# A change to a kernel

A Trainium2 kernel in raw Bass. Each change is traced through the code before it is run; then its result is given, and at the end why.

## The inputs

From the reference program:

~~~python
kernel_name = 'mk_adj_seq_d2_adj_r2_1bf499'
~~~

The reference program's inputs, by name, type and shape:

~~~text
x: float32 [32, 256, 256]
adj: int32 [32, 256, 256]
L0_gnn_Wq: float32 [256, 256]
L0_gnn_Wk: float32 [256, 256]
L0_gnn_Wv: float32 [256, 256]
L0_gnn_Wo: float32 [256, 256]
L0_gnn_bo: float32 [256]
L0_gnn_gamma: float32 [256]
L0_gnn_beta: float32 [256]
L1_gnn_Wq: float32 [256, 256]
L1_gnn_Wk: float32 [256, 256]
L1_gnn_Wv: float32 [256, 256]
L1_gnn_Wo: float32 [256, 256]
L1_gnn_bo: float32 [256]
L1_gnn_gamma: float32 [256]
L1_gnn_beta: float32 [256]
~~~

## The kernel

This version passes the check below. Parts that the changes do not touch are left out, as marked.

~~~python
from contextlib import ExitStack
import concourse.bass as bass
from concourse import mybir
F32 = mybir.dt.float32
F32R = mybir.dt.float32r
BF16 = mybir.dt.bfloat16
I32 = mybir.dt.int32
ALU = mybir.AluOpType
ACT = mybir.ActivationFunctionType
P = 128
EPS = 1e-5
MASKED = 2.0 ** 127
LAYERS = 2
FACTORS = ("WqT", "WkT", "WvT", "Wo")
# ... lines 15 to 30 stand in the diff
    assert (LC, DC) == (2, 2)
# ... lines 32 to 48 stand in the diff
    def item(k, turn):
# ... lines 50 to 63 stand in the diff
        with eng.Fori(0, TURNS) as turn:
            for k in range(FIRST, FIRST + BODY):
                slot(k, turn)
        for k in range(FIRST + BODY * TURNS, ITEMS):
            slot(k, 0)
    with ExitStack() as ctx:
        def sb(name, shape, dt=F32):
            return ctx.enter_context(nc.sbuf_tensor(name, shape, dt))
        def bank(name):
            return ctx.enter_context(nc.psum_tensor(name, [P, 2, 256], F32))
        def sem(name):
            return ctx.enter_context(nc.semaphore(name))
        ident = sb("ident", [P, P])
        warm = sb("warm", [P, P])
        minus_half = sb("minus_half", [P, LC])
# ... lines 79 to 86 stand in the diff
        w_in = {(l, w): sb(f"w_{w}{l}", [P, DC, D]) for l in range(LAYERS) for w in FACTORS}
# ... lines 88 to 94 stand in the diff
        xt_mid = [sb(f"xt_mid{i}", [P, QUADS, P]) for i in range(2)]
# ... lines 96 to 103 stand in the diff
        pt_hi = sb("pt_hi", [P, LC, L], F32R)
        pt_lo = sb("pt_lo", [P, LC, L], F32R)
        x_bias = [sb(f"x_bias{i}", [P, LC, D]) for i in range(2)]
        y = [sb(f"y{i}", [P, LC, D]) for i in range(2)]
        centred = [sb(f"centred{i}", [P, LC, D]) for i in range(2)]
# ... lines 109 to 114 left out
        neg_mean = [sb(f"neg_mean{i}", [P, LC]) for i in range(2)]
        square_sum = [sb(f"square_sum{i}", [P, LC]) for i in range(2)]
        var_eps = [sb(f"var_eps{i}", [P, LC]) for i in range(2)]
        rstd = [sb(f"rstd{i}", [P, LC]) for i in range(2)]
        ps_xt, ps_h, ps_pt, ps_o = (bank(n) for n in ("ps_xt", "ps_h", "ps_pt", "ps_o"))
# ... lines 120 to 129 stand in the diff
        vo_loaded = [sem(f"vo_loaded{l}") for l in range(LAYERS)]
        vec_loaded = [sem(f"vec_loaded{l}") for l in range(LAYERS)]
        xt_loaded = [sem(f"xt_loaded{i}") for i in range(4)]
        x_loaded = [sem(f"x_loaded{i}") for i in range(4)]
        adj_loaded = [sem(f"adj_loaded{i}") for i in range(4)]
# ... lines 135 to 140 left out
        w_psum, w_hi_done, w_lo_done = (sem(n) for n in ("w_psum", "w_hi_done", "w_lo_done"))
        h_psum, pt_psum, o_psum = (sem(n) for n in ("h_psum", "pt_psum", "o_psum"))
        sv_psum = [sem(f"sv_psum{c}") for c in range(LC)]
        s_masked = [sem(f"s_masked{c}") for c in range(LC)]
        xt_hi_done, h_hi_done, v_hi_done, pt_hi_done = (
            sem(n) for n in ("xt_hi_done", "h_hi_done", "v_hi_done", "pt_hi_done"))
        xt_lo_done, h_lo_done, v_lo_done, pt_lo_done = (
            sem(n) for n in ("xt_lo_done", "h_lo_done", "v_lo_done", "pt_lo_done"))
        prob_done, inv_done, y_done, mean_done, square_done = (
            sem(n) for n in ("prob_done", "inv_done", "y_done", "mean_done", "square_done"))
        x_bias_done, centred_done, var_done, rstd_done, normal_done = (
            sem(n) for n in ("x_bias_done", "centred_done", "var_done", "rstd_done", "normal_done"))
        mask_done, xt_psum, mid_done, out_done = (sem(n) for n in ("mask_done", "xt_psum", "mid_done", "out_done"))
        last_done = sem("last_done")
        x_rows = x.rearrange("b (c p) d -> b p c d", p=P)
        xt_rows = x_t.rearrange("b (c p) l -> b p c l", p=P)
        adj_rows = adj.rearrange("b (c p) m -> b p c m", p=P)
        out_rows = out.rearrange("b (c p) d -> b p c d", p=P)
        def by_block(tile):
            return tile[:].rearrange("p f (c a j) -> p c f a j", c=LC, a=QUADS, j=QUAD)
        def of_blocks(tile):
            return tile[:].rearrange("p a (c f j) -> p c f a j", c=LC, f=DC, j=QUAD)
        def h_bank(k):
            if k == 0:
                return ps_sv[1][:, :, 0, :]
            return ps_xt[:] if k == 1 else ps_h[:]
        def o_bank(k):
            if k in IN_PLACE:
                return (ps_o, ps_xt)[k % 2]
            return ps_o
        def y_of(k, it):
            return o_bank(k) if k in IN_PLACE else y[it.n2]
        block = ctx.enter_context(nc.Block())
        @block.sync
        def _(sp):
            def load(dst, src, loaded):
                sp.dma_start(dst[:], src).then_inc(loaded, DMA)
            def load_weight(l, w, loaded):
                load(w_in[l, w], weights[l, w].rearrange("(c p) n -> p c n", p=P), loaded[l])
            def load_xt(b):
                load(xt_in[b], xt_rows[b], xt_loaded[b])
            def load_adj(b):
                load(adj_in[b], adj_rows[b], adj_loaded[b])
            def load_x(b):
                load(x_in[b], x_rows[b], x_loaded[b])
            def load_vectors(l):
                for tile, name in ((bo, "bo"), (gamma, "gamma"), (beta, "beta")):
                    load(tile[l], weights[l, name].partition_broadcast(P), vec_loaded[l])
# ... lines 189 to 203 left out
            load_adj(2)
            load_weight(1, "WvT", vo_loaded)
            load_weight(1, "Wo", vo_loaded)
            load_x(2)
            load_adj(3)
# ... lines 209 to 218 stand in the diff
                    load(adj_in[old.b4], adj_rows[old.b + 4], adj_loaded[old.b4])
                mid = item(k - 3, turn)
                if mid is not None and mid.layer == 0 and mid.turned:
                    sp.wait_ge(blocks_done, mid.b - (TURNED.start - 1))
                    sp.dma_start(bounce_in[mid.b2], blocks[mid.b2][:]).then_inc(bounced[mid.b2], DMA)
                if mid is not None and mid.layer == 1:
                    sp.wait_ge(out_done, mid.b + 1)
                    sp.dma_start(out_rows[mid.b], x_out[:]).then_inc(stored, DMA)
                if mid is not None and mid.layer == 0 and mid.turned:
                    sp.wait_ge(bounced[mid.b2], mid.due)
                    sp.dma_start(xt_mid[mid.b2][:], bounce_out[mid.b2]).then_inc(turned_loaded[mid.b2], DMA)
            run_slots(sp, slot)
            sp.wait_ge(out_done, B - 2)
            sp.dma_start(out_rows[B - 3], x_out[:]).then_inc(stored, DMA)
            for i, (b, tile) in enumerate(((B - 2, prior_out), (B - 1, last_out))):
                for c in range(LC):
                    sp.wait_ge(last_done, i * LC + c + 1)
                    sp.dma_start(out_rows[b][:, c, :], tile[:, c, :]).then_inc(stored, DMA)
            sp.wait_ge(stored, DMA * (B - 2 + 2 * LC))
        @block.tensor
        def _(pe):
            def transpose4(dst, src):
                for f in range(2):
                    for r in range(2):
                        last = nc.tensor.transpose(dst[:, f, r * P:(r + 1) * P], src[:, r, f * P:(f + 1) * P],
                                                   ident[:])
                return last
            def product(dst, lhs_hi, lhs_lo, rhs_hi, rhs_lo):
                for r in range(2):
                    last = half_product(dst[:, r, :], r, lhs_hi, lhs_lo, rhs_hi, rhs_lo)
                return last
            def half_product(dst, r, lhs_hi, lhs_lo, rhs_hi, rhs_lo):
                rows = slice(r * P, (r + 1) * P)
                terms = [(h, g, f) for f in range(2)
                         for h, g in ((lhs_lo, rhs_hi), (lhs_hi, rhs_lo), (lhs_hi, rhs_hi))]
                for i, (h, g, f) in enumerate(terms):
                    last = nc.tensor.matmul(dst, h[:, f, rows], g[:, f, :],
                                            start=(i == 0), stop=(i == len(terms) - 1))
                return last
            def transpose_last(c):
                pe.wait_ge(prob_done, ITEMS + c)
                for f in range(2):
                    last = nc.tensor.transpose(last_pt[c][:, f, c * P:(c + 1) * P], prob[:, c, f * P:(f + 1) * P],
                                               ident[:])
                last.then_inc(pt_psum, 1)
            def combine_weights(l, i):
                lhs, rhs, loaded = ("WkT", "WqT", qk_loaded) if i == 0 else ("WvT", "Wo", vo_loaded)
                pe.wait_ge(loaded[l], 2 * DMA)
                if (l, i) == (1, 0):
                    pe.wait_ge(h_lo_done, 2)
                if (l, i) == (1, 1):
                    pe.wait_ge(v_lo_done, 3)
                for r in range(2):
                    first_a = (l, i) == (0, 0)
                    for f in range(2):
                        last = nc.tensor.matmul(ps_a[r] if first_a else ps_w[l][i][:, r, :],
                                                w_in[l, lhs][:, f, r * P:(r + 1) * P],
                                                w_in[l, rhs][:, f, :], start=(f == 0), stop=(f == 1))
                    if first_a or r == 1:
                        last.then_inc(w_psum, 1)
            pe.wait_ge(warm_set, 1)
            for i in range(WARM_UP):
                nc.tensor.matmul(ps_xt[:, 0, 0:P], warm[:], warm[:], start=True, stop=True)
            combine_weights(0, 0)
            def project(it, k):
                if k == POS[1, 0]:
# ... lines 285 to 291 stand in the diff
                    pe.wait_ge(w_lo_done, f + 1)
                    for r in range(2):
                        for i, (a, xt) in enumerate(((a_lo, xt_hi), (a_hi, xt_lo), (a_hi, xt_hi))):
                            last = nc.tensor.matmul(h_bank(0)[:, r, :], a[0][:, f, r * P:(r + 1) * P], xt[0][:, f, :],
                                                    start=(f == 0 and i == 0), stop=(f == 1 and i == 2))
# ... lines 297 to 306 stand in the diff
                pe.wait_ge(h_lo_done, 1)
                first_half_rows(0, 0)
                first_half_rows(0, 1)
            def first_values():
                pe.wait_ge(w_lo_done, C_READY[0])
# ... lines 312 to 335 stand in the diff
                    wait_items(pe, prob_done, before)
# ... lines 337 to 354 stand in the diff
                    wait_items(pe, y_done, before, lag=1)
                    half_product(o_bank(k - 1)[:, 0, :], 0, pt_hi, pt_lo, v_hi[before.n2], v_lo[before.n2])
                    transpose_last(1)
                    half_product(o_bank(k - 1)[:, 1, :], 1, pt_hi, pt_lo, v_hi[before.n2],
                                 v_lo[before.n2]).then_inc(o_psum, 1)
                elif before is not None:
                    wait_items(pe, pt_lo_done, before)
                    wait_items(pe, v_lo_done, before)
                    if k - 1 == IN_PLACE.start:
                        wait_items(pe, xt_lo_done, item(POS[1, TURNED.start - 1], 0))
                    if IN_PLACE.start + 2 < k <= IN_PLACE.stop + 1:
                        wait_items(pe, centred_done, before, lag=2)
                        wait_items(pe, square_done, before, lag=2)
                    else:
                        wait_items(pe, y_done, before, lag=1)
                    product(o_bank(k - 1), pt_hi, pt_lo, v_hi[before.n2], v_lo[before.n2]).then_inc(o_psum, 1)
# ... lines 371 to 375 left out
            end = item(LAST, 0)
            pe.wait_ge(v_lo_done, ITEMS)
            for c in range(LC):
                pe.wait_ge(pt_lo_done, ITEMS + c)
                half_product(last_o[c], c, last_pt_hi, last_pt_lo, v_hi[end.n2], v_lo[end.n2]).then_inc(o_psum, 1)
        @block.scalar
        def _(act):
            def split_first_a(r):
                act.wait_ge(w_psum, r + 1)
                nc.scalar.activation(a_hi[0][:, r, :], ps_a[r], ACT.Copy, scale=SCALE).then_inc(w_hi_done, 1)
            def split_a():
                act.wait_ge(w_psum, 4)
# ... lines 388 to 406 stand in the diff
                    act.wait_ge(xt_psum, it.b + 1 if it.b < TURNED.start else it.b + 1 - len(TURNED))
                    src = ps_xt
# ... lines 409 to 417 stand in the diff
            def normalise(it, added):
                wait_items(act, rstd_done, it)
                wait_items(act, centred_done, it)
                act.wait_ge(mid_done if added.layer == 0 else out_done, added.b + 1)
                for c in range(LC):
                    last = nc.scalar.activation(normal[it.n2][:, c, :], centred[it.n2][:, c, :], ACT.Identity,
                                                scale=rstd[it.n2][:, c:c + 1])
                last.then_inc(normal_done, 1)
            def high_half_of_last(c):
                act.wait_ge(pt_psum, ITEMS + c)
# ... lines 428 to 453 stand in the diff
                                                bias=neg_max[it.n2][:, c:c + 1],
                                                accum_out=row_sum[it.n2][:, c:c + 1])
                    if c == LC - 1 or k == LAST:
                        last.then_inc(prob_done, 1)
                    if k == LAST and c == 1:
# ... lines 459 to 464 stand in the diff
                    normalise(old, added)
            split_first_a(0)
            high_half_of_x(item(0, 0))
            split_first_a(1)
            high_half_of_x(item(1, 0))
            high_half_of_h(item(0, 0), 0)
            split_c(0)
            run_slots(act, slot)
            prior, end = item(LAST - 1, 0), item(LAST, 0)
            wait_items(act, mean_done, prior)
            square_rows(prior, LAST - 1, 0)
            square_rows(prior, LAST - 1, 1).then_inc(square_done, 1)
            act.wait_ge(mean_done, ITEMS)
            square_rows(end, LAST, 0)
            act.wait_ge(mean_done, ITEMS + 1)
            square_rows(end, LAST, 1).then_inc(square_done, 1)
        @block.vector
        def _(dve):
# ... lines 483 to 485 left out
            def split_first_a(r):
                dve.wait_ge(w_hi_done, r + 1)
                nc.vector.scalar_tensor_tensor(a_lo[0][:, r, :], ps_a[r], SCALE, a_hi[0][:, r, :].bitcast(F32),
                                               ALU.mult, ALU.subtract).then_inc(w_lo_done, 1)
            def split_a():
                dve.wait_ge(w_hi_done, A_READY[1])
                nc.vector.scalar_tensor_tensor(a_lo[1][:], ps_w[1][0], SCALE, a_hi[1][:].bitcast(F32),
# ... lines 493 to 515 stand in the diff
                    dve.wait_ge(gamma_done, ORDER[k][0] + 1)
                wait_items(dve, square_done if k in IN_PLACE else mean_done, it)
                for c in range(LC):
                    last = nc.vector.scalar_tensor_tensor(centred[it.n2][:, c, :], y_of(k, it)[:, c, :],
                                                          neg_mean[it.n2][:, c:c + 1], gamma[it.layer][:],
                                                          ALU.add, ALU.mult)
                last.then_inc(centred_done, 1)
            def finish(it, dst):
                wait_items(dve, rstd_done, it)
                wait_items(dve, centred_done, it)
# ... lines 526 to 528 left out
            def mask_scores(it, before, c):
                if it is not None:
                    wait_items(dve, sv_psum[c], it)
                    dve.wait_ge(mask_done, it.b + 1)
                if before is not None:
                    last = nc.vector.reciprocal(row_inv[before.n2][:, c:c + 1], row_sum[before.n2][:, c:c + 1])
                    if c == LC - 1:
                        last.then_inc(inv_done, 1)
                if it is not None:
                    nc.vector.tensor_tensor_reduce(out=ps_sv[it.n2][:, c, 0, :], in0=ps_sv[it.n2][:, c, 0, :],
                                                   in1=mask[it.mask][:, c, :], scale=1.0, scalar=3.0e38,
                                                   op0=ALU.add, op1=ALU.min,
                                                   accum_out=neg_max[it.n2][:, c:c + 1]).then_inc(s_masked[c], 1)
            def residual(it, k):
                wait_items(dve, square_done, it, lag=2)
                wait_items(dve, inv_done, it)
                wait_items(dve, o_psum, it)
                wait_items(dve, x_bias_done, it)
                for c in range(LC):
                    last = nc.vector.scalar_tensor_tensor(y_of(k, it)[:, c, :], o_bank(k)[:, c, :],
                                                          row_inv[it.n2][:, c:c + 1], x_bias[it.n2][:, c, :],
                                                          ALU.mult, ALU.add, accum_out=y_sum[it.n2][:, c:c + 1])
                last.then_inc(y_done, 1)
# ... lines 552 to 555 left out
                return nc.vector.tensor_scalar(neg_mean[it.n2][:, c:c + 1], y_sum[it.n2][:, c:c + 1],
                                               -1.0 / D, None, ALU.mult)
            def low_half_of_last(c):
                rows = slice(c * P, (c + 1) * P)
                dve.wait_ge(pt_hi_done, ITEMS + c)
# ... lines 561 to 585 stand in the diff
                if k == 2:
# ... lines 587 to 595 stand in the diff
                    if ORDER[k - 3][1] >= TURNED.start + 2:
                        wait_items(dve, xt_lo_done, item(POS[1, ORDER[k - 3][1] - 2], turn))
                    nc.vector.transpose(blocks[mid.b2][:].rearrange("p b (q j) -> p q b j", j=QUAD),
                                        x_mid[mid.b4][:].rearrange("p c (f i b) -> p (c f) b i", f=DC, b=QUADS, i=QUAD)
                                        ).then_inc(blocks_done, 1)
            def make_mask(it):
                dve.wait_ge(adj_loaded[it.b4], it.round * DMA + DMA)
                nc.vector.tensor_scalar(mask[it.mask][:], adj_in[it.b4][:], 0.0, MASKED, ALU.is_equal,
                                        ALU.mult).then_inc(mask_done, 1)
            first = item(0, 0)
            split_first_a(0)
            low_half(first, xt_hi_done, xt_lo[0][:], xt_in[0][:], xt_hi[0][:], xt_lo_done)
            split_first_a(1)
            low_half_of_h(first, 0)
            split_c(0)
            make_mask(first)
            run_slots(dve, slot)
            low_half_of_last(1)
            prior, end = item(LAST - 1, 0), item(LAST, 0)
            residual(prior, LAST - 1)
            for c in range(LC):
                last = nc.vector.reciprocal(row_inv[end.n2][:, c:c + 1], row_sum[end.n2][:, c:c + 1])
            last.then_inc(inv_done, 1)
            wait_items(dve, square_done, end, lag=2)
            wait_items(dve, inv_done, end)
            wait_items(dve, x_bias_done, end)
            for c in range(LC):
                dve.wait_ge(o_psum, ITEMS + c)
# ... lines 624 to 626 left out
                dve.wait_ge(y_done, ITEMS + c)
                mean_of(end, c).then_inc(mean_done, 1)
            centre(prior, LAST - 1)
            dve.wait_ge(mean_done, ITEMS + 1)
            centre(end, LAST)
            finish(prior, prior_out)
            dve.wait_ge(out_done, B - 2)
            finish(end, last_out)
        @block.gpsimd
        def _(pool):
# ... lines 637 to 641 left out
                pool.wait_ge(vec_loaded[l], 3 * DMA)
                nc.gpsimd.tensor_scalar(gamma[l][:], gamma[l][:], ROOT_D, 0.0, ALU.mult,
                                        ALU.add).then_inc(gamma_done, 1)
            def per_row(tile):
                return tile[:].unsqueeze(1).to_broadcast([P, LC, D])
# ... lines 647 to 657 stand in the diff
            def add_beta(it, k, turn):
                wait_items(pool, normal_done, it)
                if it.layer == 0:
                    if ORDER[k][1] >= 4:
                        wait_items(pool, xt_lo_done, item(POS[1, ORDER[k][1] - 4], turn))
                    nc.gpsimd.tensor_tensor(x_mid[it.b4][:], normal[it.n2][:], per_row(beta[0]),
                                            ALU.add).then_inc(mid_done, 1)
                else:
                    if not isinstance(it.b, int) or it.b > 0:
                        pool.wait_ge(stored, it.b * DMA)
                    nc.gpsimd.tensor_tensor(x_out[:], normal[it.n2][:], per_row(beta[1]),
                                            ALU.add).then_inc(out_done, 1)
            def bias_of_x(it, k):
                if it.layer == 0:
                    pool.wait_ge(x_loaded[it.b4], it.round * DMA + DMA)
                else:
                    pool.wait_ge(mid_done, it.b + 1)
                wait_items(pool, y_done, it, lag=2)
                src = x_in[it.b4] if it.layer == 0 else x_mid[it.b4]
                nc.gpsimd.tensor_tensor(x_bias[it.n2][:], src[:], per_row(bo[it.layer]),
                                        ALU.add).then_inc(x_bias_done, 1)
            def deviation(it):
                wait_items(pool, square_done, it)
                nc.gpsimd.tensor_tensor(var_eps[it.n2][:], square_sum[it.n2][:], d_eps[:], ALU.add).then_inc(var_done, 1)
                wait_items(pool, var_done, it)
# ... lines 683 to 702 stand in the diff
                    nc.gpsimd.tensor_tensor(normal[old.n2][:], centred[old.n2][:],
                                            rstd[old.n2][:].unsqueeze(2).to_broadcast([P, LC, D]),
                                            ALU.mult).then_inc(normal_done, 1)
# ... lines 706 to 712 stand in the diff
            run_slots(pool, slot)
            add_beta(item(LAST - 2, 0), LAST - 2, 0)
            deviation(item(LAST - 1, 0))
            deviation(item(LAST, 0))
_VECTORS = ("bo", "gamma", "beta")
def kernel(**inputs):
# ... lines 719 to 731 left out
    for l in range(LAYERS):
        for w in FACTORS:
            a = inputs[f"L{l}_gnn_{w[:2]}"]
            weights[l, w] = dram_in(f"L{l}_{w}", _np.transpose(a) if w.endswith("T") else a)
        for w in _VECTORS:
            weights[l, w] = dram_in(f"L{l}_{w}", inputs[f"L{l}_gnn_{w}"])
# ... lines 738 to 741 left out
~~~

## The check

Each version is built for the chip and then run in the instruction-level simulator with its race detector on. The run must end, and the outputs must be finite and agree with the reference within bounds. A version can fail by a data race, a semaphore race, a deadlock, NaN or inf, wrong values, a read of memory that it has not written, or a refusal by the build. The simulator fills memory that was never written with NaN and refuses most reads of bytes that still belong to an earlier tile.

## Change 1, to the kernel above

~~~diff
--- before.py
+++ after.py
@@ -15,16 +15,16 @@
 WARM_UP = 7
 DMA = 16
 class Item:
-    def __init__(self, layer, n, b, n2, n4, b4, round, mask, turned, b2, due):
+    def __init__(self, layer, n, b, n2, n8, b4, round, mask, turned, b2, due):
         self.layer, self.n, self.b = layer, n, b
         self.turned, self.b2, self.due = turned, b2, due
-        self.n2, self.n4, self.b4, self.round = n2, n4, b4, round
+        self.n2, self.n8, self.b4, self.round = n2, n8, b4, round
         self.mask = mask
 def item_order(graphs):
-    order = [(0, b) for b in range(5)] + [(1, 0), (1, 1)]
-    for b in range(5, graphs - 1):
-        order += [(0, b), (1, b - 3)]
-    return order[:-1] + [(0, graphs - 1)] + [(1, b) for b in range(graphs - 5, graphs)]
+    order = [(0, b) for b in range(6)] + [(1, 0), (1, 1)]
+    for b in range(6, graphs, 2):
+        order += [(0, b), (0, b + 1), (1, b - 4), (1, b - 3)]
+    return order + [(1, b) for b in range(graphs - 4, graphs)]
 def gnn_two_layers(nc, x, x_t, adj, weights, out):
     B, L, D = x.shape
     LC, DC = L // P, D // P
@@ -32,17 +32,16 @@
     ORDER = item_order(B)
     ITEMS = len(ORDER)
     POS = {pair: k for k, pair in enumerate(ORDER)}
-    FIRST, BODY = 10, 8
+    FIRST, BODY = 13, 16
     TURNS = (ITEMS - FIRST - 9) // BODY
     assert all(ORDER[k + BODY * t] == (ORDER[k][0], ORDER[k][1] + BODY // 2 * t)
-               for k in range(FIRST - 4, FIRST + BODY + 2) for t in range(TURNS))
-    SPARE, SPARE_MASK = (0, B - 5), 4
+               for k in range(FIRST - 4, FIRST + BODY + 4) for t in range(TURNS))
     LAST = ITEMS - 1
+    PAIRED = range(8, 60)
     QUADS, QUAD = 4, 32
-    TURNED = range(2, B - 3)
-    IN_PLACE = range(5, 56)
-    ON_SCALAR = [*IN_PLACE, *range(ITEMS - 5, ITEMS - 2)]
-    EARLY = POS[0, B - 2]
+    TURNED = range(4, B - 2)
+    IN_PLACE = range(7, 58)
+    ON_SCALAR = range(7, ITEMS - 2)
     UNTURNED = [k for k, (layer, b) in enumerate(ORDER) if layer == 1 and b not in TURNED]
     SCALE = -1.0 / float(D) ** 0.5
     ROOT_D = float(D) ** 0.5
@@ -50,14 +49,28 @@
         if not 0 <= k < ITEMS:
             return None
         layer, b = ORDER[k]
-        return Item(layer, n=turn * BODY + k, b=turn * (BODY // 2) + b, n2=k % 2, n4=k % 4, b4=b % 4,
-                    round=turn + b // 4, mask=SPARE_MASK if b in SPARE and isinstance(turn, int) else b % 4,
+        return Item(layer, n=turn * BODY + k, b=turn * (BODY // 2) + b, n2=k % 2, n8=k % 8, b4=b % 4,
+                    round=turn * 2 + b // 4, mask=b % 8,
                     turned=b in TURNED, b2=(b - TURNED.start) % 2,
                     due=turn * (BODY // 4 * DMA) + ((b - TURNED.start) // 2 + 1) * DMA)
     def wait_items(eng, sem, it, lag=0):
         if isinstance(it.n, int) and it.n - lag + 1 <= 0:
             return
         eng.wait_ge(sem, it.n + (1 - lag))
+    def next_x(k):
+        if k < 5:
+            return [k + 2]
+        if k in (5, 6):
+            return [k + 2, 8] if k == 5 else [9, 10]
+        if k + 4 in PAIRED:
+            return [k + 4]
+        return [k + 2] if PAIRED.stop <= k + 2 < ITEMS else []
+    def next_h(k):
+        if k + 2 in PAIRED:
+            return k + 2
+        return k + 1 if k < PAIRED.start - 1 or PAIRED.stop <= k + 1 < ITEMS else None
+    def h_ready(k):
+        return 2 - k % 2 if k in PAIRED else 1
     def run_slots(eng, slot):
         for k in range(FIRST):
             slot(k, 0)
@@ -79,8 +92,9 @@
         d_eps = sb("d_eps", [P, LC])
         a_hi = [sb(f"a_hi{l}", [P, DC, D], F32R) for l in range(LAYERS)]
         a_lo = [sb(f"a_lo{l}", [P, DC, D], F32R) for l in range(LAYERS)]
-        hc_hi = [[sb(f"hc_hi{l}{i}", [P, DC, 2, L], F32R) for i in range(2)] for l in range(LAYERS)]
-        hc_lo = [[sb(f"hc_lo{l}{i}", [P, DC, 2, L], F32R) for i in range(2)] for l in range(LAYERS)]
+        hc_hi = [sb(f"hc_hi{l}", [P, DC, 3, L], F32R) for l in range(LAYERS)]
+        hc_lo = [sb(f"hc_lo{l}", [P, DC, 3, L], F32R) for l in range(LAYERS)]
+        H_AND_C = (slice(0, 3, 2), slice(1, 3, 1))
         bo = [sb(f"bo{l}", [P, D]) for l in range(LAYERS)]
         gamma = [sb(f"gamma{l}", [P, D]) for l in range(LAYERS)]
         beta = [sb(f"beta{l}", [P, D]) for l in range(LAYERS)]
@@ -88,7 +102,7 @@
         xt_in = [sb(f"xt_in{i}", [P, DC, L]) for i in range(4)]
         x_in = [sb(f"x_in{i}", [P, LC, D]) for i in range(4)]
         adj_in = [sb(f"adj_in{i}", [P, LC, L], I32) for i in range(4)]
-        mask = [sb(f"mask{i}", [P, LC, L], BF16) for i in range(5)]
+        mask = [sb(f"mask{i}", [P, LC, L], BF16) for i in range(8)]
         x_mid = [sb(f"x_mid{i}", [P, LC, D]) for i in range(4)]
         x_out = sb("x_out", [P, LC, D])
         blocks = [sb(f"blocks{i}", [P, QUADS, P]) for i in range(2)]
@@ -96,8 +110,8 @@
         bounce = [nc.dram_tensor(f"bounce{i}", [QUADS, QUAD, QUADS, P], F32, kind="Internal").ap() for i in range(2)]
         bounce_in = [t.rearrange("a i b e -> (a i) b e") for t in bounce]
         bounce_out = [t.rearrange("a i b e -> (i b) a e") for t in bounce]
-        xt_hi = [sb(f"xt_hi{i}", [P, DC, L], F32R) for i in range(4)]
-        xt_lo = [sb(f"xt_lo{i}", [P, DC, L], F32R) for i in range(4)]
+        xt_hi_all, xt_lo_all = sb("xt_hi", [P, 8, DC, L], F32R), sb("xt_lo", [P, 8, DC, L], F32R)
+        xt_hi, xt_lo = ([t[:, i] for i in range(8)] for t in (xt_hi_all, xt_lo_all))
         v_hi = [sb(f"v_hi{i}", [P, LC, D], F32R) for i in range(2)]
         v_lo = [sb(f"v_lo{i}", [P, LC, D], F32R) for i in range(2)]
         prob = sb("prob", [P, LC, L])
@@ -120,10 +134,10 @@
         ps_sv = [ctx.enter_context(nc.psum_tensor(f"ps_sv{i}", [P, LC, 2, L], F32)) for i in range(2)]
         ps_a = [ps_o[:, 0, :], ps_h[:, 0, :]]
         ps_w = [[None, ps_pt[:]], [ps_xt[:], ps_sv[0][:, 0]]]
-        A_READY, C_READY, COPIED = (2, 5), (3, 6), (4, 7)
+        A_READY, C_READY = (2, 4), (3, 5)
         last_out = normal[LAST % 2]
         prior_out = square[(LAST - 1) % 2]
-        last_pt_hi, last_pt_lo = xt_hi[(LAST - 1) % 4], xt_lo[(LAST - 1) % 4]
+        last_pt_hi, last_pt_lo = xt_hi[(LAST - 1) % 8], xt_lo[(LAST - 1) % 8]
         last_pt = [ps_xt, ps_pt]
         last_o = [ps_h[:, 0, :], ps_sv[(LAST - 1) % 2][:, 0, 0, :]]
         qk_loaded = [sem(f"qk_loaded{l}") for l in range(LAYERS)]
@@ -209,10 +223,11 @@
             load_x(3)
             load_vectors(1)
             def slot(k, turn):
-                old = item(k - 2, turn)
+                it, old = item(k, turn), item(k - 2, turn)
+                if it.layer == 0 and ORDER[k][1] + 4 < B:
+                    wait_items(sp, xt_lo_done, it)
+                    load(xt_in[it.b4], xt_rows[it.b + 4], xt_loaded[it.b4])
                 if old is not None and old.layer == 0 and ORDER[k - 2][1] + 4 < B:
-                    wait_items(sp, xt_lo_done, old)
-                    load(xt_in[old.b4], xt_rows[old.b + 4], xt_loaded[old.b4])
                     wait_items(sp, x_bias_done, old)
                     load(x_in[old.b4], x_rows[old.b + 4], x_loaded[old.b4])
                     sp.wait_ge(mask_done, old.b + 1)
@@ -285,7 +300,25 @@
                     pe.wait_ge(w_lo_done, A_READY[1])
                 wait_items(pe, xt_lo_done, it)
                 wait_items(pe, h_lo_done, it, lag=2 if k in (1, 2) else 1)
-                product(h_bank(k), a_hi[it.layer], a_lo[it.layer], xt_hi[it.n4], xt_lo[it.n4]).then_inc(h_psum, 1)
+                product(h_bank(k), a_hi[it.layer], a_lo[it.layer], xt_hi[it.n8], xt_lo[it.n8]).then_inc(h_psum, 1)
+            def project_pair(it, r):
+                wait_items(pe, xt_lo_done, it, lag=r - 1)
+                wait_items(pe, h_lo_done, it, lag=1)
+                rows, first = slice(r * P, (r + 1) * P), it.n8 - r
+                terms = [(a, xt, f) for f in range(DC)
+                         for a, xt in ((a_lo, xt_hi_all), (a_hi, xt_lo_all), (a_hi, xt_hi_all))]
+                for i, (a, xt, f) in enumerate(terms):
+                    last = nc.tensor.matmul(ps_h[:], a[it.layer][:, f, rows], xt[:, first:first + 2, f, :],
+                                            start=(i == 0), stop=(i == len(terms) - 1))
+                last.then_inc(h_psum, 1)
+            def project_next(k, turn):
+                n = next_h(k)
+                if n is None:
+                    return
+                if n in PAIRED:
+                    project_pair(item(n, turn), n % 2)
+                else:
+                    project(item(n, turn), n)
             def first_project():
                 pe.wait_ge(xt_lo_done, 1)
                 for f in range(2):
@@ -297,10 +330,10 @@
                 last.then_inc(h_psum, 1)
             def first_half_rows(side, c):
                 rows = slice(c * P, (c + 1) * P)
-                hi, lo = hc_hi[0][0], hc_lo[0][0]
+                hi, lo = hc_hi[0], hc_lo[0]
                 terms = [(u, w, f) for f in range(DC) for u, w in ((xt_lo, hi), (xt_hi, lo), (xt_hi, hi))]
                 for i, (u, w, f) in enumerate(terms):
-                    last = nc.tensor.matmul(ps_sv[0][:, c, side, :], u[0][:, f, rows], w[:, f, side, :],
+                    last = nc.tensor.matmul(ps_sv[0][:, c, side, :], u[0][:, f, rows], w[:, f, 2 * side, :],
                                             start=(i == 0), stop=(i == len(terms) - 1))
                 return last
             def first_scores():
@@ -312,24 +345,30 @@
                 first_half_rows(1, 0).then_inc(sv_psum[0], 1)
                 first_half_rows(1, 1).then_inc(sv_psum[1], 1)
             def scores_and_values(it, k):
-                if k == 1:
-                    pe.wait_ge(w_lo_done, COPIED[0])
-                elif k == 4:
+                if k == 4:
                     pe.wait_ge(w_lo_done, C_READY[1])
-                wait_items(pe, h_lo_done, it)
+                wait_items(pe, h_lo_done, it, lag=1 - h_ready(k))
                 wait_items(pe, v_lo_done, it, lag=2)
-                xh, xl, hh, hl = xt_hi[it.n4], xt_lo[it.n4], hc_hi[it.layer][it.n2], hc_lo[it.layer][it.n2]
+                xh, xl, hh, hl = xt_hi[it.n8], xt_lo[it.n8], hc_hi[it.layer], hc_lo[it.layer]
                 for c in range(LC):
                     rows = slice(c * P, (c + 1) * P)
                     terms = [(u, w, f) for f in range(DC) for u, w in ((xl, hh), (xh, hl), (xh, hh))]
                     for i, (u, w, f) in enumerate(terms):
-                        last = nc.tensor.matmul(ps_sv[it.n2][:, c, :, :], u[:, f, rows], w[:, f, :, :],
+                        last = nc.tensor.matmul(ps_sv[it.n2][:, c, :, :], u[:, f, rows], w[:, f, H_AND_C[it.n2], :],
                                                 start=(i == 0), stop=(i == len(terms) - 1))
                     last.then_inc(sv_psum[c], 1)
+            def transpose_mid(later, n):
+                wait_items(pe, xt_lo_done, later, lag=1)
+                if n == UNTURNED[0]:
+                    pe.wait_ge(w_lo_done, A_READY[1])
+                if n == UNTURNED[TURNED.start]:
+                    pe.wait_ge(centred_done, IN_PLACE.stop)
+                    pe.wait_ge(square_done, IN_PLACE.stop)
+                pe.wait_ge(mid_done, later.b + 1)
+                transpose4(ps_xt, x_mid[later.b4]).then_inc(xt_psum, 1)
             def slot(k, turn):
-                it, before, after, later = (item(k + d, turn) for d in (0, -1, 1, 2))
-                if after is not None:
-                    project(after, k + 1)
+                it, before = item(k, turn), item(k - 1, turn)
+                project_next(k, turn)
                 if k == 1:
                     combine_weights(1, 0)
                 if before is not None:
@@ -337,18 +376,15 @@
                     transpose4(ps_pt, prob).then_inc(pt_psum, 1)
                 if k == 3:
                     combine_weights(1, 1)
-                if later is not None and later.layer == 1 and not later.turned:
-                    if k + 2 == POS[1, 0]:
-                        pe.wait_ge(w_lo_done, A_READY[1])
-                    if k + 2 == UNTURNED[TURNED.start]:
-                        pe.wait_ge(centred_done, IN_PLACE.stop)
-                        pe.wait_ge(square_done, IN_PLACE.stop)
-                    pe.wait_ge(mid_done, later.b + 1)
-                    transpose4(ps_xt, x_mid[later.b4]).then_inc(xt_psum, 1)
+                for n in next_x(k):
+                    if n in UNTURNED:
+                        transpose_mid(item(n, turn), n)
                 if k > 0:
                     scores_and_values(it, k)
                 else:
                     first_values()
+                if k == PAIRED.start - 2:
+                    project_pair(item(PAIRED.start, 0), 0)
                 if k == LAST:
                     transpose_last(0)
                     wait_items(pe, pt_lo_done, before)
@@ -388,19 +424,15 @@
                 nc.scalar.activation(a_hi[1][:], ps_w[1][0], ACT.Copy, scale=SCALE).then_inc(w_hi_done, 1)
             def split_c(l):
                 act.wait_ge(w_psum, 2 * l + 3)
-                nc.scalar.activation(hc_hi[l][0][:, :, 1, :], ps_w[l][1], ACT.Copy).then_inc(w_hi_done, 1)
-            def copy_c(l):
-                act.wait_ge(w_hi_done, C_READY[l])
-                nc.scalar.activation(hc_hi[l][1][:, :, 1, :], hc_hi[l][0][:, :, 1, :].bitcast(F32),
-                                     ACT.Copy).then_inc(w_hi_done, 1)
+                nc.scalar.activation(hc_hi[l][:, :, 2, :], ps_w[l][1], ACT.Copy).then_inc(w_hi_done, 1)
             def high_half(it, psum_ready, dst, src, done):
                 wait_items(act, psum_ready, it)
                 nc.scalar.activation(dst, src, ACT.Copy).then_inc(done, 1)
             def high_half_of_x(it):
-                wait_items(act, sv_psum[1], it, lag=4)
+                wait_items(act, sv_psum[1], it, lag=8)
                 if it.layer == 1 and it.turned:
                     act.wait_ge(turned_loaded[it.b2], it.due)
-                    nc.scalar.activation(by_block(xt_hi[it.n4]), of_blocks(xt_mid[it.b2]),
+                    nc.scalar.activation(by_block(xt_hi[it.n8]), of_blocks(xt_mid[it.b2]),
                                          ACT.Copy).then_inc(xt_hi_done, 1)
                     return
                 if it.layer == 1:
@@ -409,9 +441,12 @@
                 else:
                     act.wait_ge(xt_loaded[it.b4], it.round * DMA + DMA)
                     src = xt_in[it.b4]
-                nc.scalar.activation(xt_hi[it.n4][:], src[:], ACT.Copy).then_inc(xt_hi_done, 1)
+                nc.scalar.activation(xt_hi[it.n8][:], src[:], ACT.Copy).then_inc(xt_hi_done, 1)
             def high_half_of_h(it, k):
-                high_half(it, h_psum, hc_hi[it.layer][it.n2][:, :, 0, :], h_bank(k)[:], h_hi_done)
+                if k in PAIRED:
+                    high_half(it, h_psum, hc_hi[it.layer][:, it.n2, 0:2, :], ps_h[:], h_hi_done)
+                else:
+                    high_half(it, h_psum, hc_hi[it.layer][:, :, it.n2, :], h_bank(k)[:], h_hi_done)
             def square_rows(it, k, c):
                 return nc.scalar.activation(square[it.n2][:, c, :], y_of(k, it)[:, c, :], ACT.Square,
                                             bias=neg_mean[it.n2][:, c:c + 1], accum_out=square_sum[it.n2][:, c:c + 1])
@@ -428,26 +463,25 @@
                 nc.scalar.activation(last_pt_hi[:, :, c * P:(c + 1) * P], last_pt[c][:, :, c * P:(c + 1) * P],
                                      ACT.Copy).then_inc(pt_hi_done, 1)
             def slot(k, turn):
-                it, before, after, later, old, added = (item(k + d, turn) for d in (0, -1, 1, 2, -2, -4))
-                if later is not None and (later.layer == 0 or later.turned and k >= EARLY):
-                    high_half_of_x(later)
-                if after is not None:
-                    high_half_of_h(after, k + 1)
-                if k == 0:
-                    copy_c(0)
+                it, before, old, added = (item(k + d, turn) for d in (0, -1, -2, -4))
+                for n in next_x(k):
+                    if ORDER[n][0] == 0 and k != PAIRED.start - 3:
+                        high_half_of_x(item(n, turn))
+                if next_h(k) is not None:
+                    high_half_of_h(item(next_h(k), turn), next_h(k))
                 if before is not None:
                     high_half(before, pt_psum, pt_hi[:], ps_pt[:], pt_hi_done)
                 if old is not None:
                     wait_items(act, mean_done, old)
                     square_rows(old, k - 2, 0)
                     square_rows(old, k - 2, 1).then_inc(square_done, 1)
-                if later is not None and later.layer == 1 and not (later.turned and k >= EARLY):
-                    high_half_of_x(later)
+                for n in next_x(k):
+                    if ORDER[n][0] == 1 or k == PAIRED.start - 3:
+                        high_half_of_x(item(n, turn))
                 if k == 2:
                     split_a()
                 if k == 3:
                     split_c(1)
-                    copy_c(1)
                 for c in range(LC):
                     wait_items(act, s_masked[c], it)
                     last = nc.scalar.activation(prob[:, c, :], ps_sv[it.n2][:, c, 0, :], ACT.Exp, scale=-1.0,
@@ -459,6 +493,8 @@
                         high_half_of_last(0)
                     last = nc.scalar.activation(v_hi[it.n2][:, c, :], ps_sv[it.n2][:, c, 1, :], ACT.Copy)
                 last.then_inc(v_hi_done, 1)
+                if k == PAIRED.start - 2:
+                    high_half_of_h(item(PAIRED.start, 0), PAIRED.start)
                 if k == LAST:
                     high_half_of_last(1)
                 if k - 2 in ON_SCALAR:
@@ -493,23 +529,20 @@
                                                ALU.mult, ALU.subtract).then_inc(w_lo_done, 1)
             def split_c(l):
                 dve.wait_ge(w_hi_done, C_READY[l])
-                nc.vector.tensor_tensor(hc_lo[l][0][:, :, 1, :], ps_w[l][1],
-                                        hc_hi[l][0][:, :, 1, :].bitcast(F32), ALU.subtract).then_inc(w_lo_done, 1)
-            def copy_c(l):
-                dve.wait_ge(w_lo_done, C_READY[l])
-                dve.wait_ge(w_hi_done, COPIED[l])
-                nc.vector.tensor_copy(hc_lo[l][1][:, :, 1, :],
-                                      hc_lo[l][0][:, :, 1, :].bitcast(F32)).then_inc(w_lo_done, 1)
+                nc.vector.tensor_tensor(hc_lo[l][:, :, 2, :], ps_w[l][1],
+                                        hc_hi[l][:, :, 2, :].bitcast(F32), ALU.subtract).then_inc(w_lo_done, 1)
             def low_half(it, hi_done, dst, src, hi, done):
                 wait_items(dve, hi_done, it)
                 nc.vector.tensor_tensor(dst, src, hi.bitcast(F32), ALU.subtract).then_inc(done, 1)
             def low_half_of_h(it, k):
-                low_half(it, h_hi_done, hc_lo[it.layer][it.n2][:, :, 0, :], h_bank(k)[:],
-                         hc_hi[it.layer][it.n2][:, :, 0, :], h_lo_done)
+                if k in PAIRED:
+                    low_half(it, h_hi_done, hc_lo[it.layer][:, it.n2, 0:2, :], ps_h[:],
+                             hc_hi[it.layer][:, it.n2, 0:2, :], h_lo_done)
+                else:
+                    low_half(it, h_hi_done, hc_lo[it.layer][:, :, it.n2, :], h_bank(k)[:],
+                             hc_hi[it.layer][:, :, it.n2, :], h_lo_done)
             def low_half_of_pt(it):
                 low_half(it, pt_hi_done, pt_lo[:], ps_pt[:], pt_hi[:], pt_lo_done)
-            def urgent(k):
-                return k < ITEMS and ORDER[k][0] == 0 and POS[1, ORDER[k][1]] - k == 5
             def centre(it, k):
                 wait_items(dve, normal_done, it, lag=2)
                 if k in (0, POS[1, 0]):
@@ -561,25 +594,23 @@
                 nc.vector.tensor_tensor(last_pt_lo[:, :, rows], last_pt[c][:, :, rows],
                                         last_pt_hi[:, :, rows].bitcast(F32), ALU.subtract).then_inc(pt_lo_done, 1)
             def slot(k, turn):
-                it, before, after, later, old = (item(k + d, turn) for d in (0, -1, 1, 2, -2))
+                it, before, old = (item(k + d, turn) for d in (0, -1, -2))
                 if old is not None:
                     residual(old, k - 2)
-                if after is not None:
-                    low_half_of_h(after, k + 1)
-                if k == 0:
-                    copy_c(0)
+                if next_h(k) is not None:
+                    low_half_of_h(item(next_h(k), turn), next_h(k))
                 if before is not None:
                     low_half_of_pt(before)
-                if old is not None and urgent(k - 2):
-                    centre(old, k - 2)
-                if it.layer == 0 and k > 0:
+                if it.layer == 0 and k > 0 and not (k in PAIRED and k % 2 == 0):
                     make_mask(it)
                 mask_scores(it, before, 0)
-                if later is not None and later.layer == 1 and not later.turned:
-                    wait_items(dve, xt_lo_done, later, lag=1)
-                    low_half(later, xt_hi_done, xt_lo[later.n4][:], ps_xt[:], xt_hi[later.n4][:], xt_lo_done)
+                for n in next_x(k):
+                    if n in UNTURNED:
+                        later = item(n, turn)
+                        wait_items(dve, xt_lo_done, later, lag=1)
+                        low_half(later, xt_hi_done, xt_lo[later.n8][:], ps_xt[:], xt_hi[later.n8][:], xt_lo_done)
                 mask_scores(it, before, 1)
-                if old is not None and not urgent(k - 2):
+                if old is not None:
                     centre(old, k - 2)
                 if k == LAST:
                     low_half_of_last(0)
@@ -587,9 +618,11 @@
                     split_a()
                 if k == 3:
                     split_c(1)
-                    copy_c(1)
-                if it is not None:
-                    low_half(it, v_hi_done, v_lo[it.n2][:], ps_sv[it.n2][:, :, 1, :], v_hi[it.n2][:], v_lo_done)
+                low_half(it, v_hi_done, v_lo[it.n2][:], ps_sv[it.n2][:, :, 1, :], v_hi[it.n2][:], v_lo_done)
+                if k == PAIRED.start - 2:
+                    low_half_of_h(item(PAIRED.start, 0), PAIRED.start)
+                if k % 2 == 0 and k + 2 in PAIRED and ORDER[k + 2][0] == 0:
+                    make_mask(item(k + 2, turn))
                 mid = item(k - 3, turn)
                 if mid is not None and mid.layer == 0 and mid.turned:
                     dve.wait_ge(mid_done, mid.b + 1)
@@ -647,11 +680,15 @@
             def low_half_of_x(it):
                 wait_items(pool, xt_hi_done, it)
                 if it.layer == 1:
-                    nc.gpsimd.tensor_tensor(by_block(xt_lo[it.n4]), of_blocks(xt_mid[it.b2]),
-                                            by_block(xt_hi[it.n4]).bitcast(F32), ALU.subtract).then_inc(xt_lo_done, 1)
+                    nc.gpsimd.tensor_tensor(by_block(xt_lo[it.n8]), of_blocks(xt_mid[it.b2]),
+                                            by_block(xt_hi[it.n8]).bitcast(F32), ALU.subtract).then_inc(xt_lo_done, 1)
                     return
-                nc.gpsimd.tensor_tensor(xt_lo[it.n4][:], xt_in[it.b4][:], xt_hi[it.n4][:].bitcast(F32),
+                nc.gpsimd.tensor_tensor(xt_lo[it.n8][:], xt_in[it.b4][:], xt_hi[it.n8][:].bitcast(F32),
                                         ALU.subtract).then_inc(xt_lo_done, 1)
+            def low_half_of_next_x(n, turn):
+                if n - 1 in UNTURNED:
+                    wait_items(pool, xt_lo_done, item(n, turn), lag=1)
+                low_half_of_x(item(n, turn))
             wait_items(pool, xt_lo_done, item(1, 0), lag=1)
             low_half_of_x(item(1, 0))
             pool.wait_ge(consts_done, 2)
@@ -683,20 +720,20 @@
                 nc.gpsimd.tensor_tensor(rstd[it.n2][:], var_eps[it.n2][:], minus_half[:],
                                         ALU.pow).then_inc(rstd_done, 1)
             def slot(k, turn):
-                it, later, old, mid = (item(k + d, turn) for d in (0, 2, -2, -3))
+                it, old, mid = (item(k + d, turn) for d in (0, -2, -3))
+                bias_first = k in (POS[1, 0], POS[1, 1], LAST)
                 if k - 3 in ON_SCALAR:
                     add_beta(mid, k - 3, turn)
-                if k == LAST:
+                if bias_first:
                     bias_of_x(it, k)
-                early = later is not None and (later.layer == 0 or later.turned and k >= EARLY)
-                if early:
-                    if k + 1 in UNTURNED:
-                        wait_items(pool, xt_lo_done, later, lag=1)
-                    low_half_of_x(later)
+                for n in next_x(k):
+                    if ORDER[n][0] == 0 and k != PAIRED.start - 3:
+                        low_half_of_next_x(n, turn)
                 if old is not None:
                     deviation(old)
-                if later is not None and later.turned and not early:
-                    low_half_of_x(later)
+                for n in next_x(k):
+                    if ORDER[n][0] == 1 and n not in UNTURNED or ORDER[n][0] == 0 and k == PAIRED.start - 3:
+                        low_half_of_next_x(n, turn)
                 if old is not None and k - 2 not in ON_SCALAR:
                     wait_items(pool, rstd_done, old)
                     wait_items(pool, centred_done, old)
@@ -706,7 +743,7 @@
                     add_beta(old, k - 2, turn)
                 if k == 0:
                     scale_gamma(0)
-                if k < LAST:
+                if not bias_first:
                     bias_of_x(it, k)
                 if k == 3:
                     scale_gamma(1)
~~~

### Trace

1. Hunks in diff order.
 - Item, order: `n4` becomes `n8`; graphs go two of layer 0, then two of layer 1.
 - Constants: FIRST 13, BODY 16, `PAIRED = range(8, 60)`, TURNED, IN_PLACE, ON_SCALAR.
 - `item`, `next_x`, `next_h`, `h_ready`: mask index b%8, round steps by 2, lookahead tables.
 - SBUF: `hc_hi`/`hc_lo` become one tile per layer with 3 columns of blocks; masks 8; xt halves 8 slots in one tile each.
 - A_READY, C_READY renumbered; `last_pt_hi`/`last_pt_lo` index %8.
 - SP slot: xt reload moves to the item itself.
 - PE: `project_pair`, `project_next`, `transpose_mid`, an extra `project_pair` at k = 6; `H_AND_C` slices.
 - ACT, DVE, Pool: `copy_c` removed; loops over `next_x`, h through `next_h`, an extra h call at k = 6, mask and bias order changed.

2. Order and assert. The literals 58 and 60 suggest B = 32, so ITEMS = 64. ORDER is (0,0)..(0,5) at k = 0..5, (1,0),(1,1) at 6,7, groups of four from k = 8 to 59, then (1,28)..(1,31) at 60..63. TURNS = (64-13-9)//16 = 2. The assert covers k = 9..32 with shift 16, up to k = 48, all inside the groups of four; it holds. UNTURNED is [6, 7, 10, 11, 62, 63], and UNTURNED[4] = 62.

3. Item fields in the loop. Eight graphs per turn give 2 rounds per b4 (`turn * 2`), 4 bounces per b2 (64 counts), and the same b%8. Slot 13 reaches back to k = 10 and 11, whose `turned` is False, but those are layer 1 and the bounce lines test `mid.layer == 0`. Consistent.

4. Weight counters. w_hi_done: two from `split_first_a`, `split_c(0)` is 3, `split_a` 4, `split_c(1)` 5. These match A_READY (2, 4) and C_READY (3, 5). w_lo_done runs alike. Item 1 reads C from column block 2; does PE wait for it after COPIED went? `first_values` waits `w_lo_done, C_READY[0]` earlier on the same queue, which covers it.

5. `H_AND_C`: n2 = 0 takes blocks 0 and 2, n2 = 1 takes 1 and 2; `first_half_rows` uses `2 * side`, so 0 and 2. For items outside `PAIRED` they are written as `hc_hi[...][:, :, it.n2, :]` and `[:, :, 2, :]`. Names and bytes agree. Outside `PAIRED`, overwriting block n2 for item k+1 follows h_psum of item k+1, which PE issues after the scores of k-1; the Trainium skill's tensor engine page has matmuls start and complete in program order, so that reuse is ordered.

6. Space. xt adds 16 KiB per partition, masks 3 KiB, hc drops 8 KiB. The net is about 11 KiB; the visible tiles come to roughly 163 KiB against about 208 KiB usable. Not near the limit.

7. `next_x` by hand. Slots 0..4 give 2..6, slot 5 gives [7, 8], slot 6 gives [9, 10], slot 7 gives 11, then k+4 to slot 55 giving 59; slots 56, 57 give nothing; 58..61 give 60..63. Every item from 2 on occurs once, in order.

8. `next_h` by hand. Slots 0..5: k+2 is at most 7, outside PAIRED, and k < 7, so the result is k+1: items 1..6. Slot 6: `if k + 2 in PAIRED:` asks whether 8 lies in range(8, 60); it does, so the result is 8. The second return, with `k < PAIRED.start - 1`, would give 7 for k = 6, but it is not reached. Slot 7 gives 9. Where, then, is h of item 7 made? `first_project` makes item 0; the only other call is `if k == PAIRED.start - 2: project_pair(item(PAIRED.start, 0), 0)`, item 8 again. Item 7 has no projection, and item 8 has two.

9. Does a wait catch that? Count at slot 6.
 - PE enters slot 6 and `project_next(6)` calls `project_pair(item(8), 0)`. The waits are `xt_lo_done` with lag -1, so 8 + 2 = 10, and `wait_items(pe, h_lo_done, it, lag=1)`, so h_lo_done >= 8.
 - h_psum so far: item 0 and items 1..6, which is 7.
 - h_lo_done so far: `low_half_of_h(first, 0)` and DVE slots 0..5 for items 1..6, which is 7.
 - The eighth h_lo_done must come from DVE in slot 6, whose call is `low_half_of_h(item(8))`, waiting `h_hi_done` >= 9.
 - ACT in slot 6 supplies h_hi_done with `high_half_of_h(item(8))`, waiting `h_psum` >= 9. h_hi_done stands at 7.
 - h_psum stands at 7, and PE cannot add to it: its next increment lies behind the wait for h_lo_done >= 8.
 PE waits on DVE, DVE on ACT, ACT on PE. No other printed line increments h_psum, h_hi_done or h_lo_done, and lines 371 to 375 left out stand between the PE slot and `end = item(LAST, 0)`. The cycle is closed on every schedule.

10. Is slot 6 reached without an earlier stop? Slot 4 has `transpose_mid(item 6)`: xt_lo_done >= 6 is met by items 0..5 (Pool does item 5 in slot 3), w_lo_done >= 4 by DVE slot 2, mid_done >= 1 by Pool slot 2, since ON_SCALAR starts at 7. ACT then waits xt_psum >= 1 and DVE takes the low half. Slot 5: item 7 needs mid_done >= 2 (Pool slot 3), and Pool's `low_half_of_next_x(8)` waits xt_lo_done >= 8, which DVE meets with item 7. The project calls in slots 0..5 wait on h_lo_done at most 6. No stall is found before slot 6.

11. Is there an earlier race? SP reloads `xt_in` after xt_lo_done of the same item, whose subtraction is the last reader and itself waited on the high half. Eight xt slots, guarded by `sv_psum[1]` lag 8, are not reused before slot 6. Masks 0..5 are distinct, and DVE alone writes them. Nothing in the prefix shows two unordered accesses.

12. Operands of the new pair matmul: moving `xt[:, first:first + 2, f, :]` is 2 x 256 = 512 columns into `ps_h`, [P, 2, 256] fp32, which is 2 KiB. The skill's PSUM page allows one bank per matmul, so it is legal. ACT and DVE write `[:, it.n2, 0:2, :]`, shaped [P, 2, 256] as ps_h is. The build has no visible objection.

13. Weighing. Had the waits let it through, item 7's scores would use a stale block 1 of layer 1, but the run does not get there. The certain fault is the one at slot 6: PE waits for an eighth h_lo_done that needs a ninth h_psum from PE itself. It comes during the unrolled head, before the loop. The forecast is a hang.

Verdict before the run: it deadlocks (chance of passing: 3 in 100).

### Result

The version deadlocked.

~~~text
DeadlockException: Deadlock detected!
simulate(): machine quiescent with 35 timeline(s) still parked — deadlock:
  core 0 I-115: parked on SemWait { wait: SyncWait { sync_type: semaphore, id: 123, ant_name: Some("blocks_done"), wait_mode: sem_ge_imm, wait_value: Some(1), wait_reg: None }, receive_overhead_ns: 0 }
  core 0 I-2827: parked on SemWait { wait: SyncWait { sync_type: semaphore, id: 132, ant_name: Some("h_psum"), wait_mode: sem_ge_imm, wait_value: Some(9), wait_reg: None }, receive_overhead_ns: 8 }
  core 0 I-3977: parked on SemWait { wait: SyncWait { sync_type: semaphore, id: 140, ant_name: Some("h_hi_done"), wait_mode: sem_ge_imm, wait_value: Some(9), wait_reg: None }, receive_overhead_ns: 7 }
  core 0 I-5431: parked on SemWait { wait: SyncWait { sync_type: semaphore, id: 151, ant_name: Some("square_done"), wait_mode: sem_ge_imm, wait_value: Some(5), wait_reg: None }, receive_overhead_ns: 35 }
[cut]
~~~

## Trying a fix

Steps 8 and 9 found it: `next_h(6)` returns 8, so item 7 is skipped. The parked waits `h_psum` >= 9 and `h_hi_done` >= 9 are the ACT and DVE links of that cycle; PE's wait is not visible, since the message is cut.

~~~diff
--- before.py
+++ after.py
@@ -67,5 +67,5 @@
         return [k + 2] if PAIRED.stop <= k + 2 < ITEMS else []
     def next_h(k):
-        if k + 2 in PAIRED:
+        if k + 2 in PAIRED and k != PAIRED.start - 2:
             return k + 2
         return k + 1 if k < PAIRED.start - 1 or PAIRED.stop <= k + 1 < ITEMS else None
~~~

Slot 6 now makes h of item 7, raising `h_psum`, `h_hi_done` and `h_lo_done` to 8; the separate calls at `PAIRED.start - 2` then start item 8, raising them to 9, and slot 7 still takes item 9. PE needs `xt_lo_done` >= 10 there, which Pool supplies in slot 6. Slots 58 and 59 keep None and 60. A second fault in the loop or the tail, hidden until now, is the remaining risk; hand counts show none. Chance of passing: 88 in 100.

The patched version failed with a data race.

~~~text
RaceCondition: Single-core race (core 0)
WRITE(x_mid2) without proper synchronization with prior op READ(x_mid2) which is Pool instruction #63, but this WRITE is only synchronized with Pool instructions through #61.
Prior Instruction I-5494 :  PL TensorTensor wait:S[y_done]>=9 out=[dt.float32@x_bias0_set:[[512, 128], [1, 512]]] in=[dt.float32@x_mid2_set:[[512, 128], [1, 512]], dt.float32@bo1_set:[[256, 128], [0, 2], [1, 256]]] op=AluOpType.add  update:S[x_bias_done]++1
Current Instruction I-5497 :  PL TensorTensor wait:S[xt_lo_done]>=11 out=[dt.float32@x_mid2_set:[[512, 128], [1, 512]]] in=[dt.float32@normal0_set:[[512, 128], [1, 512]], dt.float32@beta0_set:[[256, 128], [0, 2], [1, 256]]] op=AluOpType.add  update:S[mid_done]++1
~~~

### A second try, on top of the first

The deadlock is gone; a race it hid now shows. The READ of `x_mid2`, waiting `y_done` >= 9, is `bias_of_x` for item 10, (1,2), last in Pool slot 10. The WRITE, waiting `xt_lo_done` >= 11, is `add_beta` for item 8, (0,6), first in slot 11. The old order kept at least four slots between such accesses in the loop; the new order leaves one. That wait covers only readers that feed item 10's xt halves, not its bias, and Pool order alone does not cover #63. Items 14 and 12 repeat the slip in slots 14 and 15, as does every later pair. A repair can wait for the bias of the same earlier graph. `add_beta` is the one place that serves all; `bias_first` shields only slots 6 and 7 there.

~~~diff
--- before.py
+++ after.py
@@ -698,4 +698,5 @@
                     if ORDER[k][1] >= 4:
                         wait_items(pool, xt_lo_done, item(POS[1, ORDER[k][1] - 4], turn))
+                        wait_items(pool, x_bias_done, item(POS[1, ORDER[k][1] - 4], turn))
                     nc.gpsimd.tensor_tensor(x_mid[it.b4][:], normal[it.n2][:], per_row(beta[0]),
                                             ALU.add).then_inc(mid_done, 1)
~~~

`add_beta` of item 8 now waits `x_bias_done` >= 11, so the read has completed. Only Pool raises that count, and the next increment follows the wait, so no semaphore race arises. No deadlock either: item 10's bias precedes it, items 6 and 7 go through `bias_first`, and in the loop bias k + 2 precedes slot k + 3. The remaining risk is another reuse shortened by the new order, in the loop or the tail. Chance of passing: 78 in 100.

The patched version passed the check.

The first hunk, run alone, ended the deadlock; with the wait added the check passes (the patched version was not run on a chip). The patch cures both faults and keeps the pairing; for graphs 4 and 5 the second wait is spare. Try 2 calls `add_beta` "the one place that serves all"; setting `bias_first` in every layer 1 slot would also serve, untried. Try 1's "hand counts show none" missed the race.

## Why change 1 failed

The rule for the deadlock is from the code: each count must be fed by an item that some slot produces. The earlier kernel projected `after`, item k + 1, in every slot but the last, so no item could be skipped.

The rule for the race is in the message: a Pool write needs a wait or an explicit drain that covers the earlier Pool read, since Pool order alone is not counted. `add_beta` does wait for `normal_done`, and in the loop that covers Pool up to the `rstd` of the same item, made two slots after it. In the old order the bias of the graph four back was read one slot before that item, well inside the cover. Now it is read in the slot of that `rstd`, after it, and falls outside.

A chip would hang too in change 1 as first run: its engines wait on the same semaphores, in the same cycle (not run). The race is less certain there. By the Trainium skill's GPSIMD page, a Q7 core starts the next Pool instruction when it has finished its own share of the one before. The read and the write of `x_mid` both start at partition 0, so each core reads and then writes its own 16 partitions. The check demands that the write be ordered after the read; whether a chip would go wrong without the added wait was not tested.

The trace in hindsight. The forecast of a hang was right, by the true cause, and the tries confirm it. The trace stopped at slot 6, so it did not reach the race that the hang hid, in slot 11.

Steps 13 and 11 are false in part. Step 13 says "item 7's scores would use a stale block 1 of layer 1"; nothing writes that block of `hc_hi[1]` before those scores. Item 6 writes block 0, `split_c(1)` block 2, and the first layer 1 pair, item 10, comes in slot 8. The block would be unwritten memory. Step 11 says that the eight xt slots "are not reused before slot 6"; `next_x(5)` gives [7, 8], so item 8, whose `n8` is 0, has its halves written over those of item 0 in slot 5. The `sv_psum[1]` wait, for 1, orders that reuse, so no race follows from it.

Step 2 took B = 32 from literals. Step 9 noted lines 371 to 375 as left out. The result settles step 10's doubt: ACT, DVE and Pool all stop in slot 6, none earlier.

To carry over. When a lookahead function switches from one-step to two-step production, list its return value for every slot across the switch, and check that each item appears exactly once, explicit extra calls included. When the order of items changes, also recount for each reused buffer whether the waits before the write still cover its last reader, on the same engine too.
